# A change to a kernel

A Trainium2 kernel in raw Bass for eight cores. Each change is traced through the code before it is run; then its result is given, and at the end why.

## The inputs

From the reference program:

~~~python
kernel_name = 'mk_seq_postln_d2_jaxref_r8_3ec474'
~~~

The reference program's inputs, by name, type and shape, before any split over the cores:

~~~text
L0_attn_x: float32 [2, 1024, 128]
L0_attn_Wq: float32 [128, 128]
L0_attn_Wk: float32 [128, 128]
L0_attn_Wv: float32 [128, 128]
L0_attn_Wo: float32 [128, 128]
L0_attn_bo: float32 [128]
L0_ffn_q_w: float32 [128, 128]
L0_ffn_q_b: float32 [128]
L0_ffn_k_w: float32 [128, 64]
L0_ffn_k_b: float32 [64]
L0_ffn_v_w: float32 [128, 64]
L0_ffn_v_b: float32 [64]
L0_ffn_o_w: float32 [128, 128]
L0_ffn_o_b: float32 [128]
L0_ffn_router_w: float32 [128, 8]
L0_ffn_router_b: float32 [8]
L0_ffn_w1: float32 [8, 128, 256]
L0_ffn_b1: float32 [8, 256]
L0_ffn_w2: float32 [8, 256, 128]
L0_ffn_b2: float32 [8, 128]
L1_attn_Wq: float32 [16, 128, 64]
L1_attn_Wk: float32 [16, 128, 64]
L1_attn_Wv: float32 [16, 128, 64]
L1_attn_proj_w: float32 [128, 1024]
L1_attn_proj_b: float32 [128]
L1_ffn_gate_w: float32 [14, 128]
L1_ffn_w1: float32 [14, 128, 256]
L1_ffn_b1: float32 [14, 256]
L1_ffn_w2: float32 [14, 256, 128]
L1_ffn_b2: float32 [14, 128]
~~~

## The kernel

This version passes the check below. Parts that the changes do not touch are left out, as marked.

~~~python
from contextlib import ExitStack, contextmanager
import concourse.bass as bass
from concourse import mybir
F32 = mybir.dt.float32
F32R = mybir.dt.float32r
BF16 = mybir.dt.bfloat16
ALU = mybir.AluOpType
ACT = mybir.ActivationFunctionType
AX = mybir.AxisListType
P = 128
D = 128
B, S = 2, 1024
CORES = 8
SHARE = CORES // B
OWN = S // SHARE
OC = OWN // P
H = 16
BANK = 512
CB = BANK // P
CH = S // P
NB = S // BANK
G = 4
HG = H // G
HD = D // H
MROW = 0
ONE = HD
E0, E1 = 8, 14
F = 256
FC = F // P
HS = 64
XP = S // H
NP = OWN // XP
EPS = 1e-5
BIG = 1e30
class Phase:
    def __init__(self, nc, tag):
        self.nc, self.tag, self.buffers, self.semaphores = nc, tag, ExitStack(), []
    def sb(self, name, shape, dt=F32):
        return self.buffers.enter_context(self.nc.sbuf_tensor(f"{self.tag}_{name}", shape, dt))
    def sem(self, name):
        self.semaphores.append(self.nc.alloc_semaphore(name=f"{self.tag}_{name}"))
        return self.semaphores[-1]
    @contextmanager
    def block(self):
        with self.buffers:
            with self.nc.Block() as block:
                yield block
            self.nc.clear_and_free_semaphores(self.semaphores)
            self.nc.all_engine_barrier()
class Banks:
    def __init__(self, ph, tensors):
        self.full = [ph.sem(f"bank{i}_full") for i in range(len(tensors))]
        self.free = [ph.sem(f"bank{i}_free") for i in range(len(tensors))]
        self.tensors = tensors
    def place(self, n):
        return n % len(self.tensors), n // len(self.tensors)
    def claim(self, pe, place):
        b, i = place
        if i:
            pe.wait_ge(self.free[b], i)
        return self.tensors[b]
    def filled(self, eng, place):
        b, i = place
        eng.wait_ge(self.full[b], i + 1)
        return self.tensors[b]
    def read(self, eng, place):
        b, i = place
        eng.wait_ge(self.free[b], i + 1)
class Kept:
    def __init__(self, nc, stack):
        def sb(name, shape, dt=F32):
            return stack.enter_context(nc.sbuf_tensor(name, shape, dt))
# ... lines 73 to 84 left out
        self.s_out = nc.alloc_semaphore(name="output_stored")
        self.s_ex1 = nc.alloc_semaphore(name="second_experts_loaded")
        self.psum = stack.enter_context(nc.psum_tensor("psum", [P, 8, BANK], F32))
    def bank(self, i):
        return self.psum[:, i, :]
    def keep_warm(self, pe, times, cols=BANK, bank=7):
        for _ in range(times):
            pe.matmul(self.bank(bank)[:, 0:cols], self.maskq[:, 0:P], self.maskq[:, 0:cols], start=True, stop=True)
    def load_table(self, act, function, i=0):
        act.activation(self.table[:, i:i + 1], self.ident[:, 0:1], function)
class HeadBuffers:
    def __init__(self, nc, stack, later):
        def sb(name, shape, dt=F32):
            return stack.enter_context(nc.sbuf_tensor(name, shape, dt))
# ... lines 99 to 106 left out
        self.own = sb("own_sb", [P, SHARE])
        self.sums = sb("sums_sb", [P, HG])
        self.pack = sb("pack_sb", [P, 32])
        self.rows = sb("rows_sb", [P, 2])
        self.onerow = sb("onerow_sb", [P, 2])
# ... lines 112 to 120 left out
class Load:
    def __init__(self, K, hb, t):
        self.K, self.hb, self.t = K, hb, t
    def place(self, ph):
        self.mf = ph.sb("mask", [P, P])
        self.s_id, self.s_w, self.s_m, self.s_pick, self.s_zero, self.s_clear, self.s_small = (ph.sem(x) for x in (
            "identity", "weights", "masks", "rounded_constants", "zeros", "mask_cleared", "constants"))
        self.s_x = [ph.sem(f"x{n}") for n in range(NB)]
        self.s_t, self.s_xt = ph.sem("transposed"), ph.sem("transposes_out")
    def sync(self, sp):
        K, hb, t = self.K, self.hb, self.t
        xv = t["x"].rearrange("(c p) d -> p c d", p=P)
        sp.dma_start(hb.X[:, 0:CB, :], xv[:, 0:CB, :]).then_inc(self.s_x[0], 16)
        sp.dma_start(K.ident[:], t["ident"]).then_inc(self.s_id, 16)
        sp.dma_start(hb.X[:, CB:, :], xv[:, CB:, :]).then_inc(self.s_x[1], 16)
        for dst, src in [(hb.hw[0][:], t["hw0"]), (hb.hb[0][:], t["hb0"]), (hb.vb[0][:], t["vb0"].partition_broadcast(P))]:
            sp.dma_start(dst, src).then_inc(self.s_w, 16)
        sp.dma_start(self.mf[:], t["mask"]).then_inc(self.s_m, 16)
        small = [(hb.onerow[:], t["onerow"]), (hb.rows[:], t["rows"]), (hb.sums[:], t["sums"]), (hb.pack[:], t["pack"])]
        for dst, src in small:
            sp.dma_start(dst, src).then_inc(self.s_small, 16)
        sp.wait_ge(self.s_small, 16 * len(small))
    def gpsimd(self, pool):
        pool.memset(self.hb.v[:], 0.0).then_inc(self.s_zero, 1)
        pool.wait_ge(self.s_zero, 1)
        pool.memset(self.hb.v[:].rearrange("p c g (j r) -> p (c g j) r", r=32)[:, :, ONE:ONE + 1], 1.0)
        t, rounded = self.t, [(self.hb.pick, "pick"), (self.K.identr, "ident"), (self.hb.sel, "sel")]
        for dst, name in rounded:
            pool.dma_start(dst[:], t[name]).then_inc(self.s_pick, 16)
        K, hb = self.K, self.hb
        pool.wait_ge(self.s_id, 16)
        pool.tensor_copy(K.identb[:], K.ident[:])
        pool.wait_ge(self.s_m, 16)
        pool.wait_ge(self.s_clear, 1)
        pool.tensor_copy(K.maskq[:, BANK - P:], self.mf[:])
        pool.wait_ge(self.s_pick, 16 * len(rounded))
    def vector(self, dve):
        K, hb = self.K, self.hb
        dve.memset(K.maskq[:], 0.0).then_inc(self.s_clear, 1)
        dve.memset(hb.mz[:].bitcast(F32), 0.0)
        dve.memset(hb.rr[:].bitcast(F32), 0.0)
        for n in range(NB):
            dve.wait_ge(self.s_t, n + 1)
            dve.tensor_copy(hb.XT[:, BANK * n:BANK * n + BANK], K.bank(6 + n)).then_inc(self.s_xt, 1)
    def tensor(self, pe):
        K, hb = self.K, self.hb
        pe.wait_ge(self.s_clear, 1)
        K.keep_warm(pe, 7, BANK - P)
        pe.wait_ge(self.s_id, 16)
        for n in range(NB):
            pe.wait_ge(self.s_x[n], 16)
            for c in range(CB):
                last = pe.transpose(K.bank(6 + n)[:, P * c:P * c + P], hb.X[:, CB * n + c, :], K.ident[:])
            last.then_inc(self.s_t, 1)
        pe.wait_ge(self.s_w, 48)
def project_phase(nc, K, hb, tag, layer, queries, load=None):
    ph = Phase(nc, tag)
    banks = Banks(ph, [K.bank(i) for i in range(6)])
    s_hi = ph.sem("hi_made")
    nq = queries.shape[1]
    width = min(BANK, nq)
    units = [(0, BANK * n, BANK) for n in range(NB)] + [(1, a, width) for a in range(0, nq, width)] + \
            [(2, BANK * n, BANK) for n in range(NB)]
    if load:
        load.place(ph)
        units.sort(key=lambda u: u[1])
    weights, bias, vb = hb.hw[layer], hb.hb[layer], hb.vb[layer]
    rounded = [sum(kind < 2 for kind, _, _ in units[:n + 1]) for n in range(len(units))]
    with ph.block() as block:
        if load:
            block.sync(load.sync)
            block.gpsimd(load.gpsimd)
        @block.tensor
        def _(pe):
            if load:
                load.tensor(pe)
            for n, (kind, a, cols) in enumerate(units):
                w = banks.claim(pe, banks.place(n))
                if load:
                    pe.wait_ge(load.s_xt, a // BANK + 1)
                if kind < 2:
                    last = pe.matmul(w[:, 0:cols], weights[:, kind, :], (queries if kind else hb.XT)[:, a:a + cols],
                                     start=True, stop=True)
                else:
                    for c in range(CB):
                        last = pe.matmul(w[:, P * c:P * c + P], hb.XT[:, a + P * c:a + P * c + P],
                                         weights[:, kind, :], start=True, stop=True)
                last.then_inc(banks.full[n % 6], 1)
        @block.scalar
        def _(act):
            if load:
                act.wait_ge(load.s_clear, 1)
                act.activation(K.table[:, 0:1], K.maskq[:, 0:1], ACT.Identity)
                act.wait_ge(load.s_w, 48)
            for n, (kind, a, cols) in enumerate(units):
                if kind < 2:
                    w = banks.filled(act, banks.place(n))
                    act.activation(hb.hi[kind][:, a:a + cols], w[:, 0:cols], ACT.Identity,
                                   bias=bias[:, kind:kind + 1]).then_inc(s_hi, 1)
        @block.vector
        def _(dve):
            if load:
                load.vector(dve)
                dve.wait_ge(load.s_w, 48)
                dve.wait_ge(load.s_zero, 1)
            for n, (kind, a, cols) in enumerate(units):
                w = banks.filled(dve, banks.place(n))
                if kind < 2:
                    dve.wait_ge(s_hi, rounded[n])
                    last = dve.scalar_tensor_tensor(hb.lo[kind][:, a:a + cols], w[:, 0:cols], bias[:, kind:kind + 1],
                                                    hb.hi[kind][:, a:a + cols].bitcast(F32), ALU.add, ALU.subtract)
                else:
                    c = a // P
                    last = dve.tensor_tensor(
                        hb.v[:, c:c + CB].rearrange("p c g (j r) -> p c (g j) r", r=32)[:, :, :, 0:HD],
                        w.rearrange("p (c h r) -> p c h r", c=CB, r=HD),
                        vb[:].rearrange("p (h r) -> p h r", r=HD).unsqueeze(1).broadcast_to([P, CB, H, HD]), ALU.add)
                last.then_inc(banks.free[n % 6], 1)
class Job:
    def __init__(self, g, q0, qw, causal):
        self.g, self.q0, self.qw, self.causal = g, q0, qw, causal
        self.chunks = range((q0 + qw) // P if causal else CH)
        self.halves = range(2 if self.chunks[-1] >= CB else 1)
        self.each = 1 if causal else BANK // qw
        self.panels = [self.chunks[c:c + self.each] for c in range(0, len(self.chunks), self.each)]
        self.units = [(p, j, heads) for p in range(len(self.panels)) for j, heads in ((0, 2), (1, 1), (3, 1))]
        self.maxima = [(c, x, j) for x in self.halves for c in range(qw // P) for j in range(2)]
    def first(self, p):
        return max(0, P * self.panels[p][0] - self.q0) if self.causal else 0
    def width(self, p):
        return self.each * self.qw - self.first(p)
    def on_diagonal(self, p):
        return self.causal and P * self.panels[p][0] >= self.q0
    def keys(self, c, x):
        return min(BANK, self.q0 + P * c + P - BANK * x) if self.causal else BANK
    def diagonal(self, c, x):
        return self.causal and BANK * x + self.keys(c, x) == self.q0 + P * c + P
def attention_steps(jobs, late):
    timed, ready, made = [], [], {}
    vector, after = 0.0, {}
    for n, job in enumerate(jobs):
        if n >= 2:
            vector = max(vector, ready[n - 2])
        if job.g not in made:
            made[job.g] = True
            timed += [(vector - KEYS_AHEAD, ("keys", job.g, 0)), (vector - KEYS_AHEAD + 0.1, ("queries", job.g, 0))]
        before = vector - 1.0
        for i, (c, x, j) in enumerate(job.maxima):
            timed.append((before, ("max", n, i)))
            before, vector = vector, vector + 2 * job.keys(c, x) * VECTOR_NS + VECTOR_FIXED
        timed.append((vector + 0.4, ("top", n, 0)))
        ready.append(vector + 2.0)
    scalar = 0.0
    for n, job in enumerate(jobs):
        scalar = max(scalar, ready[n])
        before = scalar - 0.5
        for i, (p, j, heads) in enumerate(job.units):
            timed.append((before, ("score", n, i)))
            before, scalar = scalar, scalar + heads * job.width(p) * SCALAR_NS + SCALAR_FIXED
            if j + heads == HG:
                timed.append((scalar + (1.6 if job.on_diagonal(p) else 0.7), ("weigh", n, p)))
        timed.append((scalar + 2.6, ("out", n, 0)))
        if n < len(jobs) - late:
            timed += [(scalar + 8.0, ("reciprocal", n, 0)), (scalar + 14.0, ("inverse", n, 0))]
        else:
            timed += [(scalar + at, (kind, n, 0)) for kind, at in (("sums", 3.4), ("spread", 4.2), ("pack", 5.4))]
    return [s for _, s in sorted(timed, key=lambda x: x[0])]
VECTOR_NS, VECTOR_FIXED, SCALAR_NS, SCALAR_FIXED, KEYS_AHEAD = 1.04e-3, 0.15, 0.83e-3, 0.17, 4.0
WORK_STEPS = ("max", "top", "keys", "queries", "inverse", "sums", "spread", "pack")
WORK = 2
TURNS = (0, 1), (2,), (0,), (1, 2), (0,), (2,)
RING, OUTPUTS = 4, 4
def attention_phase(nc, K, hb, tag, jobs, scale, late, ahead=()):
    ph = Phase(nc, tag)
    kp, qp, v, rr = hb.kp, hb.qp, hb.v, hb.rr
    widest = max(job.qw for job in jobs)
    pr = [ph.sb(f"pr{i}", [P, HG, BANK]) for i in range(RING)]
    mx = ph.sb("mx", [P, 2, CB, 2, HG])
    oe = [ph.sb(f"oe{i}", [P, widest]) for i in range(OUTPUTS)]
    inv = [ph.sb(f"inv{i}", [P, widest]) for i in range(2)]
    ct = [ph.sb(f"ct{i}", [P, widest]) for i in range(2)]
    dn = ph.sb("dn", [P, 2, 16])
    rd = ph.sb("rd", [P, 16])
    inverses = [ph.sb(f"inverses{i}", [P, CB * HG]) for i in range(2)]
    rh = ph.sb("rh", [P, 2, 16], F32R)
    banks = Banks(ph, [K.psum[:, 2 * i:2 * i + 2, :] for i in range(WORK)])
    o_ps = K.bank(7)
    s_step = ph.sem("vector_step")
    s_mx = ph.sem("half_maxima")
    s_st, s_p, s_pv, s_oe = (ph.sem(x) for x in ("scores", "exp_done", "weighed", "outputs_read"))
    s_dn, s_rd, s_rr, s_ct = (ph.sem(x) for x in (
        "denominators_spread", "reciprocals", "reciprocals_back", "context"))
    s_ctc = [ph.sem(f"context_packed{i}") for i in range(2)]
    s_ahead, s_sel, s_k = ph.sem("ahead"), ph.sem("masked"), ph.sem("even_keys")
    steps, last = attention_steps(jobs, late), len(jobs) - 1
    work = {s: banks.place(n) for n, s in enumerate(s for s in steps if s[0] in WORK_STEPS)}
    unit_no = {s[1:]: n for n, s in enumerate(s for s in steps if s[0] == "score")}
    keys_no = {s[1]: n for n, s in enumerate(s for s in steps if s[0] == "keys")}
    panel_no = {s[1:]: n for n, s in enumerate(s for s in steps if s[0] == "weigh")}
    unit_banks, user = [], {}
    for at in range(len(unit_no)):
        taken = TURNS[at % len(TURNS)]
        unit_banks.append((taken, max(user.get(b, -1) for b in taken)))
        user.update(dict.fromkeys(taken, at))
    panel_units = {(n, jobs[n].units[i][0]): at + 1 for (n, i), at in unit_no.items()}
    selected = {(n, p): at for at, (n, p) in enumerate(k for k in panel_no if jobs[k[0]].on_diagonal(k[1]))}
    def tile(at, w):
        taken = unit_banks[at][0]
        return K.psum[:, WORK * 2 + taken[0]:WORK * 2 + taken[-1] + 1, 0:w]
    with ph.block() as block:
        @block.sync
        def _(sp):
            for kind, n, i in steps:
                if kind == "out" and n <= last - late:
                    qw = jobs[n].qw
                    sp.wait_ge(s_oe, n + 1)
                    sp.dma_start(dn[:, n % 2, 0:qw // 32],
                                 oe[n % OUTPUTS][ONE::32, 0:qw].rearrange("j (a f) -> j a f", a=32)).then_inc(s_dn, 16)
                if kind == "reciprocal":
                    qw = jobs[n].qw
                    sp.wait_ge(s_rd, n + 1)
                    if n:
                        banks.read(sp, work["inverse", n - 1, 0])
                    for part in range(2):
                        sp.dma_start(rr[ONE + part::32, 0:qw].bitcast(F32).rearrange("j (a f) -> j a f", a=32),
                                     rh[:, part, 0:qw // 32].bitcast(F32)).then_inc(s_rr, 16)
                if kind == "out" and n == 0:
                    for dst, src in ahead:
                        sp.dma_start(dst, src).then_inc(s_ahead, 16)
                if kind == "inverse":
                    job = jobs[n]
                    sp.wait_ge(s_ct, n + 1)
                    for j in range(HG):
                        sp.dma_start(hb.ctc[HD * (HG * job.g + j):HD * (HG * job.g + j + 1), job.q0:job.q0 + job.qw],
                                     ct[n % 2][32 * j:32 * j + HD, 0:job.qw]).then_inc(s_ctc[n % 2], 16)
            for i in range(2):
                sp.wait_ge(s_ctc[i], 16 * HG * len(jobs[i:last - late + 1:2]))
            if ahead:
                sp.wait_ge(s_ahead, 16 * len(ahead))
        @block.gpsimd
        def _(pool):
            zero = pool.to_reg(0.0)
            for s in steps:
                kind, n, i = s
                if kind == "weigh" and jobs[n].on_diagonal(i):
                    a = jobs[n].first(i)
                    x = pr[panel_no[n, i] % RING][:, :, a:a + P]
                    pool.wait_ge(s_p, panel_units[n, i])
                    pool.affine_select(x, x, [[0, HG], [1, P]], ALU.is_ge, zero, base=0,
                                       channel_multiplier=-1).then_inc(s_sel, 1)
                if kind == "inverse":
                    job = jobs[n]
                    banks.read(pool, work[s])
                    if n >= 2:
                        pool.wait_ge(s_ctc[n % 2], 16 * HG * (n // 2))
                    pool.tensor_tensor(ct[n % 2][:, 0:job.qw], oe[n % OUTPUTS][:, 0:job.qw], inv[n % 2][:, 0:job.qw],
                                       ALU.mult).then_inc(s_ct, 1)
        @block.scalar
        def _(act):
            K.load_table(act, ACT.Exp)
            for s in steps:
                kind, n, i = s
                if kind == "keys":
                    w = banks.filled(act, work[s])
                    act.activation(kp[:, 0, n, :].rearrange("p (x k) -> p x k", x=NB), w, ACT.Identity,
                                   bias=hb.onerow[:, 0:1], scale=hb.rows[:, 0:1]).then_inc(s_k, 1)
                if kind == "top":
                    job, w = jobs[n], banks.filled(act, work[s])
                    act.activation(qp[:, job.g, job.q0:job.q0 + job.qw], w[:, 0, 0:job.qw], ACT.Copy)\
                       .then_inc(banks.free[work[s][0]], 1)
                if kind == "score":
                    job = jobs[n]
                    p, j, heads = job.units[i]
                    at, a, w = unit_no[n, i], job.first(p), job.width(p)
                    act.wait_ge(s_st, at + 1)
                    if panel_no[n, p] >= RING:
                        act.wait_ge(s_pv, panel_no[n, p] - RING + 1)
                    act.activation(pr[panel_no[n, p] % RING][:, j:j + 2 * heads - 1:2, a:a + w], tile(at, w), ACT.Exp,
                                   scale=scale).then_inc(s_p, 1)
                if kind == "out":
                    act.wait_ge(s_pv, panel_no[n, len(jobs[n].panels) - 1] + 1)
                    if n >= OUTPUTS:
                        act.wait_ge(s_ct, n - OUTPUTS + 1)
                    act.activation(oe[n % OUTPUTS][:, 0:jobs[n].qw], o_ps[:, 0:jobs[n].qw], ACT.Copy).then_inc(s_oe, 1)
                if kind == "pack":
                    job, w = jobs[n], banks.filled(act, work[s])
                    r = slice(32 * job.g, 32 * job.g + 32)
                    act.activation(hb.ctc[r, job.q0:job.q0 + job.qw], w[r, 0, 0:job.qw], ACT.Copy)\
                       .then_inc(banks.free[work[s][0]], 1)
                if kind == "inverse":
                    w = banks.filled(act, work[s])
                    if n >= 2:
                        act.wait_ge(s_ct, n - 1)
                    act.activation(inv[n % 2][:, 0:jobs[n].qw], w[:, 0, 0:jobs[n].qw], ACT.Copy)\
                       .then_inc(banks.free[work[s][0]], 1)
        @block.vector
        def _(dve):
            for s in steps:
                kind, n, i = s
                if kind == "keys":
                    w = banks.filled(dve, work[s])
                    dve.wait_ge(s_k, keys_no[n] + 1)
                    dve.tensor_scalar(kp[:, 1, n, :].rearrange("p (x k) -> p x k", x=NB), w, hb.rows[:, 1:2],
                                      hb.onerow[:, 1:2], ALU.mult, ALU.add).then_inc(banks.free[work[s][0]], 1)
                if kind == "queries":
                    w = banks.filled(dve, work[s])
                    nq = max(job.q0 + job.qw for job in jobs)
                    if nq > BANK:
                        src, dst = w, qp[:, n, :].rearrange("p (x k) -> p x k", x=NB)
                    else:
                        src, dst = w[:, 0, 0:nq], qp[:, n, 0:nq]
                    dve.tensor_copy(dst, src).then_inc(banks.free[work[s][0]], 1)
                if kind == "sums":
                    w, cols = banks.filled(dve, work[s]), HG * (jobs[n].qw // P)
                    dve.reciprocal(inverses[n % 2][:, 0:cols], w[:, 0, 0:cols]).then_inc(banks.free[work[s][0]], 1)
                if kind == "spread":
                    w, qw = banks.filled(dve, work[s]), jobs[n].qw
                    if n - 2 > last - late:
                        banks.filled(dve, work["pack", n - 2, 0])
                    elif n >= 2:
                        dve.wait_ge(s_ctc[n % 2], 16 * HG * (n // 2))
                    dve.tensor_tensor(ct[n % 2][:, 0:qw], oe[n % OUTPUTS][:, 0:qw], w[:, 0, 0:qw], ALU.mult)\
                       .then_inc(banks.free[work[s][0]], 1)
                if kind == "max":
# ... lines 445 to 448 left out
                    if n >= 2 and i == 0:
                        banks.filled(dve, work["top", n - 2, 0])
                    dst = mx[:, n % 2, c, x, j::2] if len(job.halves) == 2 else \
                        mz[:, c, 32 * j + MROW::64]
                    dve.reduce_max(dst, w[:, :, 0:keys], AX.X, negate=True).then_inc(banks.free[work[s][0]], 1)
                    if len(job.halves) == 2 and i == len(job.maxima) - 1:
                        for unit in range(i - WORK + 1, i + 1):
                            banks.read(dve, work["max", n, unit])
                        dve.tensor_tensor(mz[:, 0:job.qw // P, MROW::32], mx[:, n % 2, 0:job.qw // P, 0, :],
                                          mx[:, n % 2, 0:job.qw // P, 1, :], ALU.min).then_inc(s_mx, 1)
                if kind == "reciprocal":
                    f = jobs[n].qw // 32
                    dve.wait_ge(s_dn, 16 * (n + 1))
                    dve.reciprocal(rd[:, 0:f], dn[:, n % 2, 0:f]).then_inc(s_step, 1)
                    if n:
                        dve.wait_ge(s_rr, 32 * n)
# ... lines 465 to 470 left out
        def _(pe):
            pairs = 0
            for s in steps:
# ... lines 474 to 489 left out
                if kind == "top":
                    job, w = jobs[n], banks.claim(pe, work[s])[:, 0, :]
                    a = slice(job.q0, job.q0 + job.qw)
                    if len(job.halves) == 2:
                        pairs += 1
                        pe.wait_ge(s_mx, pairs)
                    else:
                        for unit in range(len(job.maxima) - WORK, len(job.maxima)):
                            banks.read(pe, work["max", n, unit])
                    pe.matmul(w[:, 0:job.qw], hb.pick[:, 2, job.g], hb.hi[1][:, a], start=True, stop=False)
# ... lines 500 to 504 left out
                if kind == "max":
# ... lines 506 to 514 left out
                    for h in range(2):
                        r = slice(64 * h, 64 * h + 64)
                        last_pass = pe.matmul(w[:, h, 0:keys], qp[r, job.g, q:q + P],
                                              kp[r, j, job.g, BANK * x:BANK * x + keys], start=True, stop=not diagonal)
                    if not n:
                        K.keep_warm(pe, 2)
                    if diagonal:
# ... lines 522 to 525 left out
                if kind == "score":
                    job = jobs[n]
                    p, j, heads = job.units[i]
                    at, a, w = unit_no[n, i], job.first(p), job.width(p)
                    if i == 0:
                        banks.read(pe, work["top", n, 0])
                    if unit_banks[at][1] >= 0:
                        pe.wait_ge(s_p, unit_banks[at][1] + 1)
                    span = w // job.each
                    for h in range(heads):
                        r = slice(64 * (j // 2 + h), 64 * (j // 2 + h) + 64)
                        for k, c in enumerate(job.panels[p]):
                            last_pass = pe.matmul(tile(at, w)[:, h, span * k:span * k + span],
                                                  kp[r, j % 2, job.g, P * c:P * c + P],
                                                  qp[r, job.g, job.q0 + a:job.q0 + job.qw], start=True, stop=True)
                    last_pass.then_inc(s_st, 1)
                if kind == "weigh":
                    job, a = jobs[n], jobs[n].first(i)
                    if (n, i) in selected:
# ... lines 545 to 547 left out
                    if n and i == 0:
                        pe.wait_ge(s_oe, n)
                    for k, c in enumerate(job.panels[i]):
                        for j in range(HG):
                            last_pass = pe.matmul(o_ps[32 * j:32 * j + 32, a:job.qw], v[:, c, job.g, 32 * j:32 * j + 32],
                                                  pr[panel_no[n, i] % RING][:, j, job.qw * k + a:job.qw * k + job.qw],
                                                  start=(c == 0), stop=(c == job.chunks[-1]))
                    last_pass.then_inc(s_pv, 1)
                if kind == "sums":
                    w = banks.claim(pe, work[s])[:, 0, :]
                    pe.wait_ge(s_oe, n + 1)
                    for c in range(jobs[n].qw // P):
                        last_pass = pe.matmul(w[:, HG * c:HG * c + HG], oe[n % OUTPUTS][:, P * c:P * c + P], hb.sums[:],
                                              start=True, stop=True)
                    last_pass.then_inc(banks.full[work[s][0]], 1)
                if kind == "spread":
                    w = banks.claim(pe, work[s])[:, 0, :]
                    banks.read(pe, work["sums", n, 0])
                    for c in range(jobs[n].qw // P):
                        for j in range(HG):
                            each = inverses[n % 2][:, HG * c + j:HG * c + j + 1].broadcast_to([P, 32])
                            last_pass = pe.matmul(w[32 * j:32 * j + 32, P * c:P * c + P], each, K.ident[:],
                                                  start=True, stop=True)
                    last_pass.then_inc(banks.full[work[s][0]], 1)
                if kind == "pack":
                    w, g, qw = banks.claim(pe, work[s])[:, 0, :], jobs[n].g, jobs[n].qw
                    banks.read(pe, work["spread", n, 0])
                    pe.matmul(w[32 * g:32 * g + 32, 0:qw], hb.pack[:], ct[n % 2][:, 0:qw], start=True,
                              stop=True).then_inc(banks.full[work[s][0]], 1)
                if kind == "inverse":
                    w = banks.claim(pe, work[s])[:, 0, :]
                    pe.wait_ge(s_rr, 32 * (n + 1))
                    pe.matmul(w[:, 0:jobs[n].qw], hb.sel[:], rr[:, 0:jobs[n].qw], start=True,
                              stop=True).then_inc(banks.full[work[s][0]], 1)
WARM = 14
def norm_phase(nc, K, tag, X, XT, add, hb=None, out=None, split=False, router=None):
# ... lines 584 to 602 left out
    with ph.block() as block:
        @block.sync
        def _(sp):
            if out is not None:
                ov = out.rearrange("(c p) d -> p c d", p=P)
                for n in range(nb):
                    sp.wait_ge(s_x, n + 1)
                    sp.dma_start(ov[:, cb * n:cb * n + cb, :], X[:, cb * n:cb * n + cb, :]).then_inc(K.s_out, 16)
                sp.wait_ge(K.s_out, 16 * nb)
        @block.gpsimd
        def _(pool):
            for n in range(nb):
                xs = X[:, cb * n:cb * n + cb, :]
                other = xs if add == "moe" else K.acc[:] if add == "clip" else bias.unsqueeze(1).broadcast_to([P, cb, D])
                pool.tensor_tensor(z[:, n], xs, other, ALU.add).then_inc(s_z, 1)
        @block.scalar
        def _(act):
            def evacuate(n):
                w = banks.filled(act, banks.place(n))
                a = slice(cols * n, cols * n + cols)
                last = act.activation(XT[:, a], w[:, 0:cols], ACT.Copy)
                if split:
                    last.then_inc(s_xt, 1)
                    last = act.activation(K.xh[:, a], w[:, 0:cols], ACT.Copy)
                    last.then_inc(s_xh, 1)
                    act.wait_ge(s_xh, n + 1)
                    act.sem_inc(banks.free[n % 2], 1)
                else:
                    last.then_inc(banks.free[n % 2], 1)
# ... lines 632 to 647 left out
        def _(dve):
            steps = [0]
            def then(ins):
                steps[0] += 1
                ins.then_inc(s_v, 1)
                dve.wait_ge(s_v, steps[0])
            for n in range(nb):
# ... lines 655 to 676 left out
                dve.wait_ge(s_std, n + 1)
                then(dve.reciprocal(rs[:, n % 2, :], std[:, n % 2, :]))
                dve.scalar_tensor_tensor(shift[:, n % 2, :], mv[:, n % 2, :, 0], -1.0, rs[:, n % 2, :],
                                         ALU.mult, ALU.mult).then_inc(s_rs, 1)
# ... lines 681 to 696 left out
        def _(pe):
# ... lines 698 to 713 left out
            if add == "context":
# ... lines 715 to 719 left out
                last.then_inc(banks.full[nb % 2], 1)
            if router is not None:
                pe.wait_ge(s_xt, nb)
                for c in range(OC):
# ... lines 724 to 733 left out
        def _(pe):
            pe.matmul(w, hb.hw[1][:, 3, :], hb.ctc[:, 0:OWN], start=True, stop=True).then_inc(s_y, 1)
            pe.wait_ge(s_mt, 1)
            for c in range(OC):
                pe.matmul(K.bank(6)[:, P * c:P * c + rw.shape[1]], mt[:, P * c:P * c + P], rw[:], start=True, stop=True)
        @block.scalar
        def _(act):
            act.wait_ge(s_y, 1)
            act.activation(mt[:], w, ACT.Identity, bias=hb.ob[:]).then_inc(s_mt, 1)
            act.activation(K.xh[:], w, ACT.Identity, bias=hb.ob[:]).then_inc(s_xh, 1)
        @block.vector
        def _(dve):
            dve.wait_ge(s_mt, 1)
            dve.wait_ge(s_xh, 1)
            dve.tensor_tensor(K.xl[:], mt[:], K.xh[:].bitcast(F32), ALU.subtract)
class Experts:
    def __init__(self, nc, stack, tag, experts):
        def sb(name, shape, dt=F32):
            return stack.enter_context(nc.sbuf_tensor(f"{tag}_{name}", shape, dt))
        self.n = experts
        self.w1 = sb("w1", [D, experts, F])
        self.w2 = sb("w2", [P, experts, FC, D])
        self.b1 = sb("b1", [P, experts, FC])
        self.b2 = sb("b2", [P, D])
    def split_buffers(self, nc, stack):
        self.w1h, self.w1l = (stack.enter_context(nc.sbuf_tensor(f"w1{x}_{self.n}", [D, self.n, F], F32R)) for x in "hl")
    def loads(self, t, n):
        loads = [(self.b1[:], t[f"b1_{n}"]), (self.b2[:], t[f"b2_{n}"])]
        for e in range(self.n):
            loads += [(self.w1[:, e, :], t[f"w1_{n}"][e]),
                      (self.w2[:, e], t[f"w2_{n}"][e].rearrange("(c p) d -> p c d", p=P))]
        return loads
def experts_phase(nc, K, ex, tag, weights, floor, plus, ahead=(), later=(), split=False):
    ph = Phase(nc, tag)
    E = ex.n
# ... lines 769 to 784 left out
    DOWN = len(down_ps)
    def over(x):
        return x.unsqueeze(2).broadcast_to([P, OC, E])
    with ph.block() as block:
        @block.sync
        def _(sp):
            for dst, src in ahead:
                sp.dma_start(dst, src).then_inc(s_ahead, 16)
            for dst, src in later:
                sp.dma_start(dst, src).then_inc(K.s_ex1, 16)
            if ahead:
                sp.wait_ge(s_ahead, 16 * len(ahead))
        @block.gpsimd
        def _(pool):
            pool.memset(comb[:], 0.0).then_inc(s_comb, 1)
            for e in range(0 if split else E):
                pool.wait_ge(s_wh, e + 1)
                pool.tensor_tensor(ex.w1l[:, e, :], ex.w1[:, e, :], ex.w1h[:, e, :].bitcast(F32),
                                   ALU.subtract).then_inc(s_ws, 1)
# ... lines 804 to 826 left out
        def _(dve):
            steps = [0]
            def then(ins):
                steps[0] += 1
                ins.then_inc(s_v, 1)
                dve.wait_ge(s_v, steps[0])
# ... lines 833 to 837 left out
            then(dve.reduce_sum(m[:, 1, :], pb[:], AX.X))
            then(dve.reciprocal(m[:, 2, :], m[:, 1, :]))
            then(dve.tensor_tensor(pb[:], pb[:], over(m[:, 2, :]), ALU.mult))
            for i in range(2):
# ... lines 842 to 849 left out
            then(dve.tensor_scalar(m[:, 6, :], m[:, 6, :], plus, floor, ALU.add, ALU.max))
            then(dve.reciprocal(m[:, 7, :], m[:, 6, :]))
            for i in range(2):
                then(dve.tensor_tensor(m[:, 3 + i, :], m[:, 3 + i, :], m[:, 7, :], ALU.mult))
# ... lines 854 to 866 left out
        def _(pe):
            def up(e):
                if not split:
                    pe.wait_ge(s_ws, e + 1)
                w = up_banks.claim(pe, up_banks.place(e))
                for f in range(FC):
                    a, r = slice(P * f, P * f + P), slice(OWN * f, OWN * f + OWN)
                    pe.matmul(w[:, r], ex.w1h[:, e, a], K.xh[:], start=True, stop=False)
                    pe.matmul(w[:, r], ex.w1h[:, e, a], K.xl[:], start=False, stop=False)
                    last = pe.matmul(w[:, r], ex.w1l[:, e, a], K.xh[:], start=False, stop=True)
                last.then_inc(up_banks.full[e % 3], 1)
            def down(e):
                up_banks.read(pe, up_banks.place(e))
                pe.wait_ge(s_g, (FC - 1) * (e + 1))
                if e >= DOWN:
                    pe.wait_ge(s_acc, OC * (e - DOWN + 2))
                for c in range(OC):
                    for f in range(FC):
                        last = pe.matmul(down_ps[e % DOWN][:, P * c:P * c + P], hid[e % 2][:, f, P * c:P * c + P],
                                         ex.w2[:, e, f, :], start=(f == 0), stop=(f == FC - 1))
                last.then_inc(s_dn, 1)
# ... lines 888 to 902 left out
class RowWeights:
    def __init__(self, nc, stack):
        def sb(name, shape):
            return stack.enter_context(nc.sbuf_tensor(name, shape, F32))
        self.wq = sb("wq", [D, H * HS])
        self.wk = sb("wk", [D, H * HS])
        self.wv = sb("wv", [D, H * HS])
        self.pw = sb("pw", [P, H // 2, D])
ROW_TILES = [(c, x) for c in range(CH) for x in (1, 0) if x or c < CB]
ROW_MAXIMA = [(c, x) for c in range(CH - 1, -1, -1) for x in (0, 1) if c >= CB or not x]
ROW_PROJECTIONS = [(kind, h) for kind in "qkv" for h in range(2)]
ROW_WORK, ROW_SCORES = 4, 2
ROW_WORK_STEPS = ("project", "max", "top", "denominators", "out")
def row_tile(c, x):
    return max(BANK * x, P * c), BANK * x + BANK
def row_steps():
    timed, lagging = [], []
    for n in range(NP):
        done, total = 0, sum(4 * (S - P * c) for c in range(CH))
        for c in range(CH):
            for i, (chunk, x) in enumerate(ROW_TILES):
                if chunk == c:
                    a, b = row_tile(c, x)
                    timed.append((n + done / total, ("score", n, i)))
                    done += 2 * (b - a)
            lagging.append(("weigh", n, c))
            if len(lagging) > ROW_LAG:
                timed.append((n + done / total, lagging.pop(0)))
                done += 2 * (S - P * c)
        timed += [(n - 1 + ROW_MAX_FROM + (ROW_MAX_TO - ROW_MAX_FROM) * (i + 0.5) / len(ROW_MAXIMA), ("max", n, i))
                  for i in range(len(ROW_MAXIMA))]
        timed += [(n - 1 + ROW_TOP_AT[x], ("top", n, x)) for x in range(2)]
        timed += [(n + ROW_DENOMINATORS_AT[n == NP - 1][x], ("denominators", n, x)) for x in range(2)]
    timed += [(NP + 0.1, weigh) for weigh in lagging]
    for pair in range(OC):
        timed += [(2 * pair - 2 + 0.1 + 0.1 * i, ("project", pair, i)) for i in range(len(ROW_PROJECTIONS))]
        timed.append((2 * pair + 2.9, ("out", pair, 0)))
    return [s for _, s in sorted(timed, key=lambda x: x[0])]
ROW_LAG = 2
ROW_MAX_FROM, ROW_MAX_TO, ROW_TOP_AT = 0.05, 0.95, (0.99, 0.85)
ROW_DENOMINATORS_AT = (1.05, 1.4), (0.93, 1.4)
def rows_phase(nc, K, rw, tag, scale, spare, ex, loaded):
# ... lines 945 to 956 left out
    vd = [nc.dram_tensor(f"{tag}_values{i}", [P * H, HS], F32).ap() for i in range(OC)]
# ... lines 958 to 967 left out
    TILES, UNITS = len(ROW_TILES), len(ROW_MAXIMA)
    chunk_tiles = {c: i + 1 for i, (c, _) in enumerate(ROW_TILES)}
    def heads(x, rows, h, odd):
        return x[rows, :].rearrange("p (t i) -> p i t", i=H)[:, 8 * h + odd:8 * h + 8:2, :]
    with ph.block() as block:
        @block.sync
# ... lines 974 to 1009 left out
        def _(act):
            K.load_table(act, ACT.Exp)
            for s in steps:
                kind, n, i = s
                if kind == "project":
# ... lines 1015 to 1021 left out
                    else:
                        for odd in range(2):
                            act.activation(heads((ka if what == "k" else qa)[n], slice(0, HS), h, odd),
                                           w[HS * odd:HS * odd + HS, :].rearrange("p (i t) -> p i t", i=4),
                                           ACT.Copy).then_inc(s_rnd, 1)
# ... lines 1027 to 1030 left out
                if kind == "score":
                    c, x = ROW_TILES[i]
                    a, b = row_tile(c, x)
                    at = TILES * n + i
                    act.wait_ge(s_st, at + 1)
                    if c and n:
                        act.wait_ge(s_pv, CH * (n - 1) + c + 1)
                        act.wait_ge(s_add, (CH - 1) * (n - 1) + c)
                    if not c and n >= 2:
                        banks.filled(act, work["denominators", n - 2, 1])
                    dst = pr[c][:, a - P * c:b - P * c] if c else ps[n % 2][:, a:b]
                    act.activation(dst, tiles[at % ROW_SCORES][:, 0:b - a], ACT.Exp, scale=scale).then_inc(s_p, 1)
        @block.vector
        def _(dve):
            dve.wait_ge(s_const, 2)
            for s in steps:
                kind, n, i = s
                if kind == "project" and ROW_PROJECTIONS[i][0] != "v":
# ... lines 1049 to 1051 left out
                    for odd in range(2):
                        dve.wait_ge(s_rnd, 8 * n + 2 * i + odd + 1)
                        last = dve.tensor_tensor(heads(lo[n], rows, h, odd),
                                                 w[HS * odd:HS * odd + HS, :].rearrange("p (i t) -> p i t", i=4),
                                                 heads(hi[n], slice(0, HS), h, odd).bitcast(F32), ALU.subtract)
                    last.then_inc(banks.free[work[s][0]], 1)
                if kind == "max":
# ... lines 1059 to 1070 left out
                    if (c, x) == (CB, 1):
                        banks.read(dve, work[s])
                        dve.tensor_tensor(mz[:, n % 2, CB:, HS], mx[:, n % 2, :, 0], mx[:, n % 2, :, 1],
                                          ALU.min).then_inc(s_mx, 1)
                if kind == "weigh" and i:
                    if i == 1:
                        dve.wait_ge(s_pv, CH * n + 1)
# ... lines 1078 to 1081 left out
                if kind == "denominators":
# ... lines 1083 to 1085 left out
                    a = slice(BANK // 2 * i, BANK // 2 * i + BANK // 2)
                    dve.reciprocal(ri[:, a], w[:, 0:BANK // 2]).then_inc(banks.free[work[s][0]], 1)
                    if i:
                        for x in range(2):
# ... lines 1090 to 1096 left out
        def _(pe):
            for s in steps:
# ... lines 1099 to 1132 left out
                if kind == "score":
                    c, x = ROW_TILES[i]
                    a, b = row_tile(c, x)
                    at, pair, s0 = TILES * n + i, n // 2, S * (n % 2)
                    if i < 2:
                        pe.wait_ge(s_kb, 16 * (pair + 1))
                        pe.wait_ge(s_one, pair + 1)
                        banks.read(pe, work["top", n, x])
                    if at >= ROW_SCORES:
                        pe.wait_ge(s_p, at - ROW_SCORES + 1)
                    w = tiles[at % ROW_SCORES]
                    pe.matmul(w[:, 0:b - a], ka[pair][:, s0 + P * c:s0 + P * c + P], qa[pair][:, s0 + a:s0 + b],
                              start=True, stop=False)
                    pe.matmul(w[:, 0:b - a], kb[pair][0:HS + 1, s0 + P * c:s0 + P * c + P],
                              qb[pair][0:HS + 1, s0 + a:s0 + b], start=False, stop=True).then_inc(s_st, 1)
                if kind == "weigh":
                    pe.wait_ge(s_sel, CH * n + i + 1)
                    if i == 0:
# ... lines 1151 to 1179 left out
def build(nc, t):
    with ExitStack() as stack:
        K = Kept(nc, stack)
# ... lines 1183 to 1198 left out
        with ExitStack() as layer1:
# ... lines 1200 to 1208 left out
            norm_phase(nc, K, "norm1", K.xo, K.xto, "moe")
            rows_phase(nc, K, rw, "attn2", HS ** -0.5, ex0.w1, ex1, 16 * len(second))
            norm_phase(nc, K, "norm2", K.xo, K.xto, "rows", split=True, router=K.router[1][0])
            experts_phase(nc, K, ex1, "moe1", K.router[1], 1e-10, 0.0, split=True)
        norm_phase(nc, K, "norm3", K.xo, K.xto, "clip", out=t["out"])
CAUSAL_ORDER = [(0, BANK, 0)] + [(BANK, BANK, g) for g in range(G)] + [(0, BANK, g) for g in range(1, G)]
def kernel(**inputs):
# ... lines 1216 to 1220 left out
    def head_columns(w, stride, hd):
        out = np.zeros(w.shape[:-1] + (H, HD), f32)
        out[..., :hd] = w.reshape(w.shape[:-1] + (H, stride))[..., :hd]
        return out.reshape(w.shape[:-1] + (H * HD,))
    def head_weights(wk, bk, wq, bq, wv, bv, wo, hd):
        return (np.stack([head_columns(wk, hd, hd), head_columns(wq, HD, hd), head_columns(wv, hd, hd),
                          head_columns(wo.T, hd, hd).T], axis=1),
                np.stack([head_columns(bk, hd, hd), head_columns(bq, HD, hd)], axis=1), head_columns(bv, hd, hd))
# ... lines 1229 to 1232 left out
    for g in range(G):
        for j in range(HG):
            for r in range(HD):
                src, dst = HD * (HG * g + j) + r, 32 * j + r
                pick[src, 0, g, [dst + HD, dst + 3 * HD]] = 1.0
                pick[src, 1, g, dst + 2 * HD] = 1.0
# ... lines 1239 to 1245 left out
    arrays = {
# ... lines 1247 to 1251 left out
        "sel": ((rows[:, None] // 32 == rows[None, :] // 32) & (rows[:, None] % 32 // 2 == ONE // 2)).astype(f32),
        "sums": ((rows[:, None] // 32 == np.arange(HG)) & (rows[:, None] % 32 == ONE)).astype(f32),
        "pack": ((rows[:, None] // 32 == np.arange(32) // HD) & (rows[:, None] % 32 == np.arange(32) % HD)).astype(f32),
        "hw0": hw0, "hb0": hb0, "vb0": vb0, "bo0": a["L0_attn_bo"],
        "hw1": hw1, "hb1": hb1, "vb1": vb1, "ob1": a["L0_ffn_o_b"].reshape(D, 1),
        "rw0": a["L0_ffn_router_w"],
        "rb0": a["L0_ffn_router_b"],
        "rank0": np.tile(np.arange(E0, 0, -1, dtype=f32), (P, 1)),
# ... lines 1260 to 1266 left out
        "rank1": np.tile(np.arange(E1, 0, -1, dtype=f32), (P, 1)),
# ... lines 1268 to 1274 left out
    each = [{"x": a["L0_attn_x"][i // SHARE], "own": np.tile(np.eye(SHARE, dtype=f32)[i % SHARE], (P, 1))}
# ... lines 1276 to 1278 left out
    for name in list(arrays) + ["x", "own"]:
# ... lines 1280 to 1282 left out
        tensors[name] = nc.dram_tensor(f"in_{name}", per_core[0].shape, mybir.dt.from_np(per_core[0].dtype),
                                       kind="ExternalInput").ap()
    tensors["out"] = nc.dram_tensor("out", (OWN, D), F32, kind="ExternalOutput").ap()
    build(nc, tensors)
    result = run_bass_kernel_spmd(nc, feeds, core_ids=list(range(CORES)))
    return np.concatenate([result.results[i]["out"] for i in range(CORES)]).reshape(B, S, D)
~~~

## The check

Each version is built for the chip and then run in the instruction-level simulator with its race detector on. The run must end, and the outputs must be finite and agree with the reference within bounds. A version can fail by a data race, a semaphore race, a deadlock, NaN or inf, wrong values, a read of memory that it has not written, or a refusal by the build. The simulator fills memory that was never written with NaN and refuses most reads of bytes that still belong to an earlier tile. The race detector takes semaphore waits and drains, with what follows from them, as order. Queue order serves between TensorE's matmuls and transposes, except in the row-tile case below; on another engine it does not order a compute instruction's write after an earlier compute instruction's read, whatever the distance. It also counts as data races, when nothing orders them, two engines on one PSUM bank and 32-partition quadrant, reads included; two matmuls from different row tiles of one tiling mode into one bank and quadrant; and two Pool instructions in which different Q7 cores both read or both write the same 16 partitions, the cores being counted from each operand's start partition. A wait on an engine's compute instruction covers its earlier compute instructions. Most reads of SBUF or PSUM bytes last written under another tensor's name are refused, padding included.

## Change 1, to the kernel above

~~~diff
--- before.py
+++ after.py
@@ -270,21 +270,34 @@
             before, vector = vector, vector + 2 * job.keys(c, x) * VECTOR_NS + VECTOR_FIXED
         timed.append((vector + 0.4, ("top", n, 0)))
         ready.append(vector + 2.0)
-    scalar = 0.0
+    def weigh(at, n, p):
+        timed.append((at, ("weigh", n, p)))
+        if p < len(jobs[n].panels) - 1:
+            return
+        timed.append((at + 1.3, ("out", n, 0)))
+        if n < len(jobs) - late:
+            timed.extend([(at + 7.0, ("reciprocal", n, 0)), (at + 13.0, ("inverse", n, 0))])
+        else:
+            timed.extend([(at + 2.2, ("sums", n, 0)), (at + 3.2, ("spread", n, 0)), (at + 4.4, ("pack", n, 0))])
+    scalar, lagging = 0.0, []
     for n, job in enumerate(jobs):
+        if ready[n] > scalar + 2.0:
+            for panel in lagging:
+                weigh(scalar + 1.5, *panel)
+            lagging = []
         scalar = max(scalar, ready[n])
         before = scalar - 0.5
         for i, (p, j, heads) in enumerate(job.units):
             timed.append((before, ("score", n, i)))
+            if not j:
+                lagging.append((n, p))
+                if len(lagging) > LAG:
+                    weigh(before, *lagging.pop(0))
             before, scalar = scalar, scalar + heads * job.width(p) * SCALAR_NS + SCALAR_FIXED
-            if j + heads == HG:
-                timed.append((scalar + (1.6 if job.on_diagonal(p) else 0.7), ("weigh", n, p)))
-        timed.append((scalar + 2.6, ("out", n, 0)))
-        if n < len(jobs) - late:
-            timed += [(scalar + 8.0, ("reciprocal", n, 0)), (scalar + 14.0, ("inverse", n, 0))]
-        else:
-            timed += [(scalar + at, (kind, n, 0)) for kind, at in (("sums", 3.4), ("spread", 4.2), ("pack", 5.4))]
+    for panel in lagging:
+        weigh(scalar + 1.5, *panel)
     return [s for _, s in sorted(timed, key=lambda x: x[0])]
+LAG = 2
 VECTOR_NS, VECTOR_FIXED, SCALAR_NS, SCALAR_FIXED, KEYS_AHEAD = 1.04e-3, 0.15, 0.83e-3, 0.17, 4.0
 WORK_STEPS = ("max", "top", "keys", "queries", "inverse", "sums", "spread", "pack")
 WORK = 2
~~~

### Trace

1. The diff, hunk by hunk.
 - `scalar = 0.0` and the direct weigh/out/tail entries go. A nested `weigh(at, n, p)` adds a weigh step. On a job's last panel it also adds `out` at +1.3, and either `reciprocal`/`inverse` at +7.0/+13.0 or `sums`/`spread`/`pack` at +2.2/+3.2/+4.4.
 - `lagging` holds panels whose weigh is postponed. It is flushed at `scalar + 1.5` when `ready[n] > scalar + 2.0`.
 - In the unit loop, `if not j` appends the panel. Past `LAG` entries the oldest is emitted at `before`.
 - A final flush and `LAG = 2` are added.
 - Touched through list order, among others: `pr` (RING 4), `o_ps` (bank 7), `oe`, `dn`, `rd`, `rr`, `ct`, work banks 0-3, and s_pv, s_oe, s_sel, s_dn, s_rd, s_ct, s_ctc. No shape or instruction changes.

2. Is every step emitted exactly once? `job.units` has j = 0, 1, 3 per panel, so `not j` fires once per panel. Each appended panel leaves by the pop or by a flush. `out` and its followers come only from p = len(panels)-1. `LAG` is a module global defined before any call. The score, max, top and keys times are computed as before, so `unit_no`, `unit_banks` and `keys_no` are unchanged.

3. Weigh order. Panel k is popped at `before` of panel k+2, unit 0, which is the start of panel k+1's last unit (or job start - 0.5). These times rise. Flushed panels sit at scalar+1.5, while the next job's first `before` is ready-0.5 > scalar+1.5. The sort is stable with a time key, so panel order is FIFO and `panel_no` still follows score order. All three scores of panel k lie before its weigh, which is what `pool.wait_ge(s_p, panel_units[n, i])` needs.

4. Does the ring of four deadlock with a lag of two? Act at panel m waits `s_pv >= m - RING + 1`, so it is enough that weigh m-4 precedes score m in the list. Weigh m-4 stands right after score (m-2, unit 0), or earlier if it was flushed. Example: panel 4 needs weigh 0, listed at panel 2's first unit; panel 5 needs weigh 1, listed at panel 3. No forward wait appears, and the overwrite of `pr` is ordered by s_pv, itself behind s_sel on diagonal panels.

5. Bank 7 between jobs: PE has `if n and i == 0: pe.wait_ge(s_oe, n)`. If weigh (n+1,0) stood before out(n) with a score between, PE would wait for act and act for PE. Let T be the time of weigh (n,last), popped at panel 1 of job n+1. Then out(n) is T+1.3, and weigh (n+1,0) is popped at panel 2.
 - The gap is (w0·0.83e-3+0.17) + (3·w1·0.83e-3+0.34).
 - For q0=0 jobs w0=512, w1=384: 0.595+1.296 = 1.89.
 - For q0=512 jobs and 256-wide non-causal jobs (each=2, width 512): 0.595+1.615 = 2.21.
 - Both exceed 1.3.
 - Flushed: T = end+1.5, out = end+2.8. Weigh (n+1,0) comes at least three microseconds after ready > end+2.

 So out(n) always precedes it.

6. A score of job n+1 may now stand before out(n). Act runs that score first. It needs `s_st` from PE's score of the same step, and PE's weigh (n,last) is also independent of out(n). Out then waits s_pv of the last panel, already listed. No cycle; bank 7 is handed over by s_pv, then s_oe.

7. `keep_warm(pe, 2)` inside `max` writes bank 7 for n = 0 only. Job 0's maxima precede its scores and hence weigh (0,0). The order there is unchanged, so no accumulation is cleared.

8. Does `dn`/`rd` reuse depend on list order? Sync's out(n) DMA increments s_dn, and DVE waits `16*(n+1)`. With two in flight, that wait could be met by the wrong increments. DVE also rewrites `rd` in reciprocal(n) while the earlier `rh` computation reads it. Both are ordered if sync's reciprocal(n-1), with `sp.wait_ge(s_rd, n)`, precedes out(n): T(n-1)+7.0 < T(n)+1.3, so T must advance by more than 5.7.
 - The shortest job (0,512) has widths 512+384+256+128=1280: 4·1280·0.83e-3+12·0.17 = 6.29.
 - The worst pair is T(n-1) = start+1.615 unflushed and T(n) = end+1.5 flushed: 6.17.
 - The 8-panel jobs give about 15.1, non-causal ones 8.84.

 The order holds with 0.47 to spare. Lines 465 to 470, partly the `rh` code, are not shown.

9. Reciprocal(n) on sync reads inverse(n-1)'s bank: T(n-1)+13 against T(n)+7 needs 6.0, and 6.17 meets it. Even reversed, inverse(n-1) does not depend on sync's reciprocal(n), so nothing would lock.

10. `ct` and `oe`. Where job n-2 is not a late one, spread(n) waits s_ctc for inverse(n-2): T(n-2)+13 against T(n)+3.2 needs 9.8; two jobs give at least 12.4. Out(n), n>=4, waits `s_ct >= n-3`; T(n-4) is at least 25 earlier, against the 11.7 needed. The value of `late` is set in omitted code and is unchanged.

11. Work banks: `place` is recomputed from the list, with PE claiming in list order and each `free` increment following its claim. Increments by act and DVE on one `free` are separated by the next claim. `top` reads the last two maxima places explicitly, whichever steps now fall between them. Interleaving sums, spread, pack or inverse elsewhere changes the place numbers.

12. Pool: `inverse` and `affine_select` keep list order. Inverse waits on act's earlier inverse and on s_ctc of n-2, both listed earlier. `selected` numbers the same FIFO panels, so s_sel counts match. All its operands start at partition 0, so the Q7 core split agrees.

13. Row tiles: scores with 64-row operands keep their banks and `s_p` waits. Weighs use 128 rows into bank 7 only, so moving them adds no shared bank.

14. Weighing: no wait examined points forward in the list, and every buffer reuse keeps its semaphore. The riskiest place is `dn`/`rd`/s_dn with the short jobs, closed by `sp.wait_ge(s_rd, n + 1)` staying ahead of the next out. Next is bank 7, closed by `pe.wait_ge(s_oe, n)` with out listed first. The change appears to be a pure rescheduling; the forecast is a pass.

Verdict before the run: it passes the check (chance of passing: 88 in 100).

### Result

The version passed the check. It also gave the right result on a Trainium2 chip.

## Why change 1 passed

A near version deadlocked:

~~~text
DeadlockException: Deadlock detected!
simulate(): machine quiescent with 31 timeline(s) still parked — deadlock:
  core 0 I-1330: parked on SemWait { wait: SyncWait { sync_type: semaphore, id: 105, ant_name: Some("attn0_bank1_free"), wait_mode: sem_ge_imm, wait_value: Some(16), wait_reg: None }, receive_overhead_ns: 12 }
  core 0 I-191: parked on SemWait { wait: SyncWait { sync_type: semaphore, id: 111, ant_name: Some("attn0_outputs_read"), wait_mode: sem_ge_imm, wait_value: Some(1), wait_reg: None }, receive_overhead_ns: 0 }
[cut]
~~~

From that version to this one:

~~~diff
--- before.py
+++ after.py
@@ -271,6 +271,19 @@
         timed.append((vector + 0.4, ("top", n, 0)))
         ready.append(vector + 2.0)
+    def weigh(at, n, p):
+        timed.append((at, ("weigh", n, p)))
+        if p < len(jobs[n].panels) - 1:
+            return
+        timed.append((at + 1.3, ("out", n, 0)))
+        if n < len(jobs) - late:
+            timed.extend([(at + 7.0, ("reciprocal", n, 0)), (at + 13.0, ("inverse", n, 0))])
+        else:
+            timed.extend([(at + 2.2, ("sums", n, 0)), (at + 3.2, ("spread", n, 0)), (at + 4.4, ("pack", n, 0))])
     scalar, lagging = 0.0, []
     for n, job in enumerate(jobs):
+        if ready[n] > scalar + 2.0:
+            for panel in lagging:
+                weigh(scalar + 1.5, *panel)
+            lagging = []
         scalar = max(scalar, ready[n])
         before = scalar - 0.5
@@ -280,12 +293,8 @@
                 lagging.append((n, p))
                 if len(lagging) > LAG:
-                    timed.append((before, ("weigh", *lagging.pop(0))))
+                    weigh(before, *lagging.pop(0))
             before, scalar = scalar, scalar + heads * job.width(p) * SCALAR_NS + SCALAR_FIXED
-        timed.append((scalar + 6.0, ("out", n, 0)))
-        if n < len(jobs) - late:
-            timed += [(scalar + 12.0, ("reciprocal", n, 0)), (scalar + 18.0, ("inverse", n, 0))]
-        else:
-            timed += [(scalar + at, (kind, n, 0)) for kind, at in (("sums", 7.0), ("spread", 8.0), ("pack", 9.0))]
-    timed += [(scalar + 2.0, ("weigh", *panel)) for panel in lagging]
+    for panel in lagging:
+        weigh(scalar + 1.5, *panel)
     return [s for _, s in sorted(timed, key=lambda x: x[0])]
 LAG = 2
~~~

In-order queues plus semaphore waits decide it, a rule from the code: `out` must be listed after its job's last `weigh` whenever PE, on its way to that `weigh`, waits for work that act lists after `out`. `weigh()` ensures that by adding `out` at `at + 1.3`; the flush keeps waiting panels from outlasting an idle gap longer than 2.0.

The deleted near lines put `out` at `scalar + 6.0`, wherever the weighs fell. With `CAUSAL_ORDER`, job 0 ends at 14.81, but `ready[1]` is 24.77. So `out` 0 was listed at 20.81, before `top` 1 (23.17), while weighs (0,2) and (0,3) came no earlier than 24.27, behind score (1,0). Act then waits at `out` 0 on `s_pv`, so it never frees the bank of `top` 1. PE stops in score (1,0) at `banks.read(pe, work["top", n, 0])`, in front of the weighs act needs.

The message names no engine, but the numbers fit. `top` 1 is work step 31 counted from 0, so bank 1, free count 16: `attn0_bank1_free`, `Some(16)`. The wait on `attn0_outputs_read` for 1 is likely sync's `sp.wait_ge(s_oe, n + 1)`.

Here 24.77 exceeds 14.81 + 2.0, so the flush lists the weighs at 16.31 and `out` 0 at 17.61, both before `top` 1. That layer 0 uses this job order is assumed from unprinted `build`.

The trace in hindsight. Step 6 decided it: `out` "waits s_pv of the last panel, already listed", which follows from `at + 1.3` and which the near version broke. The recounts hold: 1.89 and 2.21 in step 5, 6.29, 6.17 and 0.47 in step 8.

Step 12 has one false phrase: "Inverse waits on act's earlier inverse", "both listed earlier". Pool's `banks.read(pool, work[s])` waits for act's copy in the same `inverse` step; only the `s_ctc` wait looks back, to n-2. It closes no cycle, since act does not wait there for that Pool product. Step 11 is loose too: `top` itself reads the last two maxima places only in one-half jobs; with two halves DVE reads them and `top` waits on `s_mx`, which leads to the same conclusion.

Step 8 leaned on left-out `rh` lines and step 10 on the unprinted `late`; the pass settles both doubts for this input. Step 14 ranked `dn`/`rd` above the order that really broke.

To carry over. When a hand-made step list delays a producer, check that every consumer on an in-order queue is still listed after it, also across the longest idle gap between jobs; tie the consumer's time to the producer's.
